# A change to a kernel

A Trainium2 kernel in raw Bass. Each change is traced through the code before it is run; then its result is given, and at the end why.

## The inputs

From the reference program:

~~~python
kernel_name = 'mk_decoder_postln_d1_seqx_r2_d645f7'
~~~

The reference program's inputs, by name, type and shape:

~~~text
x: float32 [32, 100, 512]
ctx_1024: float32 [32, 722, 512]
L0_attn_Wq: float32 [512, 512]
L0_attn_Wk: float32 [512, 512]
L0_attn_Wv: float32 [512, 512]
L0_attn_Wo: float32 [512, 512]
L0_attn_bo: float32 [512]
L0_attn_w: float32 [16]
L0_attn_v: float32 [16]
L0_xattn_Wq: float32 [512, 512]
L0_xattn_bq: float32 [512]
L0_xattn_Wk: float32 [512, 512]
L0_xattn_bk: float32 [512]
L0_xattn_Wv: float32 [512, 512]
L0_xattn_bv: float32 [512]
L0_xattn_Wo: float32 [512, 512]
L0_xattn_bo: float32 [512]
L0_ffn_w_gate: int32 [1536, 512]
L0_ffn_w_up: int32 [1536, 512]
L0_ffn_w_down: int32 [512, 1536]
~~~

## The kernel

This version passes the check below. Parts that the changes do not touch are left out, as marked.

~~~python
from contextlib import ExitStack
import concourse.bass as bass
from concourse import mybir
B, T, S, D, H = 32, 100, 722, 512, 16
HD = D // H
F = 1536
P = 128
KD = D // P
KF = F // P
N = B * T
GT = 640
NG = N // GT
TT = GT // P
# ... lines 14 to 31 left out
def wait_apart(eng, sem, value, passed):
    wait(eng, sem, value)
    eng.sem_inc(passed, 1)
# ... lines 35 to 38 left out
def products(pe, out, terms, chunks, lhs, rhs):
    last = None
    for k in range(chunks):
        for n, (a, b) in enumerate(terms):
            last = pe.matmul(out, lhs(a, k), rhs(b, k),
                             start=(k == 0 and n == 0), stop=(k == chunks - 1 and n == len(terms) - 1))
# ... lines 45 to 51 left out
def split_weights(raws, targets, staging, sem_loaded, sem_high, sem_low, present=0):
# ... lines 53 to 55 left out
    def load(sp, which=every):
# ... lines 57 to 60 left out
    def high(act, which=every, chunks=range(KD)):
        for n in which:
            for k in chunks:
                wait(act, sem_loaded[n % 2], loaded(n))
                act.activation(targets[n][0][:, k, :], staging[n % 2][:, k, :], ACT.Copy).then_inc(sem_high, 1)
    def low(dve, which=every, chunks=range(KD)):
        for n in which:
            for k in chunks:
# ... lines 69 to 73 left out
def phase_qkv(nc, sem, xT, wq, wk, wv, w, v, q_d, k_d, v_d, rhat_d):
    UNITS = 2 * KD * 2 + TT
    RING = 7
    assert UNITS % RING == 0
    with ExitStack() as ctx:
        def sb(name, shape, dt=F32):
            return ctx.enter_context(nc.sbuf_tensor("A_" + name, shape, dt))
        W = [Split(sb, n, [P, KD, D]) for n in ("wq", "wk", "wv")]
        staging = [sb(f"wstage{i}", [P, KD, D]) for i in range(2)]
# ... lines 83 to 85 left out
        vo = [sb(f"v{i}", [P, TT, D]) for i in range(2)]
# ... lines 87 to 92 left out
        x_loaded, x_high, x_low = sem("A_x_loaded"), sem("A_x_high"), sem("A_x_low")
        unit_done, passed = sem("A_unit_done"), sem("A_passed")
# ... lines 95 to 112 left out
        def groups(eng, body):
            body(0, 0)
            body(1, 1)
            with eng.Fori(1, NG // 2) as i:
                for k in range(2):
                    body(2 * i + k, k)
            body(NG - 1, (NG - 1) % 2)
        def unit_out(u, par):
# ... lines 121 to 123 left out
            return vo[par][:, u - 16, :], ps[u % RING][:, 0:D]
        with nc.Block() as block:
# ... lines 126 to 129 left out
            def _(sp):
                x_cols = xT.rearrange("(k p) t -> p k t", p=P)
                def load_x(g):
                    sp.dma_start(xraw[:, :, :], x_cols[:, :, col(g * GT, GT)]).then_inc(x_loaded, 16)
                def store(g, par):
                    for n, dst in ((0, q_d), (1, k_d)):
                        wait_apart(sp, act_out, g * ACTS + 4 * (n + 1), passed)
                        wait_apart(sp, dve_out, g * DVES + 4 * (n + 1), passed)
                        sp.dma_start(dst.rearrange("(m p) t -> p m t", p=P)[:, :, col(g * GT, GT)],
                                     qk[par][n][:, :, :]).then_inc(stored[par], 16)
                    wait_apart(sp, act_out, (g + 1) * ACTS, passed)
                    wait_apart(sp, dve_out, (g + 1) * DVES, passed)
# ... lines 142 to 149 left out
                def body(g, par):
                    if not later(g):
                        return
                    sp.wait_ge(x_low, g)
                    load_x(g)
                    store(g - 1, 1 - par)
# ... lines 156 to 158 left out
                store(NG - 1, (NG - 1) % 2)
                sp.wait_ge(rhat_stored, 16)
                sp.wait_ge(stored[0], 48 * ((NG + 1) // 2))
                sp.wait_ge(stored[1], 48 * (NG // 2))
            @block.gpsimd
            def _(pool):
                def body(g, par):
                    if not later(g):
                        pool.iota(dist_i[:, :], [[-1, T]], base=0, channel_multiplier=1).then_inc(consts, 1)
                        return
                    pool.wait_ge(x_loaded, 16 * g + 16)
                    if not isinstance(g, int) or g > 1:
                        wait_apart(pool, unit_done, (g - 1) * UNITS, passed)
                    pool.tensor_copy(xs[par][0][:, :, :], xraw[:, :, :]).then_inc(x_high, 1)
                    pool.wait_ge(x_high, g)
                    pool.tensor_tensor(xs[par][1][:, :, :], xraw[:, :, :], xs[par][0][:, :, :].bitcast(F32),
                                       ALU.subtract).then_inc(x_low, 1)
# ... lines 176 to 180 left out
            def _(act):
                act.wait_ge(x_loaded, 16)
                for k in range(KD):
                    act.activation(xs[0][0][:, k, :], xraw[:, k, :], ACT.Copy).then_inc(first_high, 1)
# ... lines 185 to 192 left out
                def body(g, par):
                    if not isinstance(g, int) or g > 1:
                        act.wait_ge(stored[par], 24 * (g - par))
                    for u in range(0, UNITS, 2):
                        dst, src = unit_out(u, par)
                        act.wait_ge(unit_done, g * UNITS + u + 1)
                        act.activation(dst, src, ACT.Copy).then_inc(act_out, 1)
                        if not later(g) and u % 4 == 2 and u // 4 < QUADS:
                            table_exp(u // 4)
                groups(act, body)
            @block.vector
            def _(dve):
                dve.wait_ge(x_loaded, 16)
# ... lines 206 to 211 left out
                def table_arguments(m):
# ... lines 213 to 218 left out
                    for h in range(4 * m, 4 * m + 4):
                        dve.tensor_scalar(rhat[:, h, :], dist[:, :], neg_w[:, h:h + 1], vb[:, h:h + 1],
                                          ALU.mult, ALU.add).then_inc(arg_done, 1)
                def table_rest(m):
                    heads, done = rhat[:, 4 * m:4 * m + 4, :], 2 * m
                    dve.wait_ge(arg_exp, m + 2)
                    if m == 0:
                        dve.tensor_scalar(ev[:, :], ev[:, :], 1.0, ISQ, ALU.add, ALU.mult).then_inc(rhat_step, 1)
                    dve.tensor_scalar(heads, heads, 1.0, None, ALU.add).then_inc(arg_done, 1)
# ... lines 228 to 232 left out
                def body(g, par):
                    if not isinstance(g, int) or g > 1:
                        dve.wait_ge(stored[par], 24 * (g - par))
                    for u in range(1, UNITS, 2):
                        dst, src = unit_out(u, par)
                        dve.wait_ge(unit_done, g * UNITS + u + 1)
                        dve.tensor_copy(dst, src).then_inc(dve_out, 1)
                        if not later(g) and u // 4 < QUADS:
                            if u == 1:
                                for m in range(QUADS):
                                    table_arguments(m)
                            if u % 4 == 3:
                                table_rest(u // 4)
                groups(dve, body)
            @block.tensor
            def _(pe):
                def body(g, par):
                    pe.wait_ge(x_low, g + 1)
                    for u in range(UNITS):
                        wait_out(pe, g, u - RING)
                        if not later(g):
                            pe.wait_ge(w_low, KD * (min(u // 8, 2) + 1))
                        x = xs[par]
                        if u < 16:
                            w, m, h = u // 8, u // 2 % 4, u % 2
                            last = products(pe, ps[u % RING][:, 0:HALF], SPLIT, KD,
                                            lambda a, k: W[w][a][:, k, m * P:(m + 1) * P],
                                            lambda b, k: x[b][:, k, h * HALF:(h + 1) * HALF])
                        else:
                            i = u - 16
                            last = products(pe, ps[u % RING][:, 0:D], SPLIT, KD,
                                            lambda a, k: x[a][:, k, i * P:(i + 1) * P],
                                            lambda b, k: W[2][b][:, k, :])
                        last.then_inc(unit_done, 1)
                groups(pe, body)
def phase_self_attention(nc, sem, q_d, k_d, v_d, rhat_d, o_d, next_w, staging):
# ... lines 269 to 271 left out
    with ExitStack() as ctx:
        def sb(name, shape, dt=F32):
            return ctx.enter_context(nc.sbuf_tensor("B_" + name, shape, dt))
        def psum(name):
            return ctx.enter_context(nc.psum_tensor("B_" + name, [P, 512], F32))
        qs = [sb(f"q{i}", [P, QUADS, 2, T]) for i in range(2)]
        kd = [sb(f"kdiag{i}", [P, QUADS, 4, 2, T]) for i in range(2)]
        vs = [sb(f"v{i}", [T, 2, D]) for i in range(2)]
# ... lines 280 to 302 left out
        stored, passed = [sem("B_stored0"), sem("B_stored1")], sem("B_passed")
        def quads(eng, step):
# ... lines 305 to 307 left out
            with eng.Fori(1, PAIRS // 2) as i:
# ... lines 309 to 315 left out
        with nc.Block() as block:
            @block.sync
            def _(sp):
# ... lines 319 to 331 left out
                def load_v(p, par):
                    sp.dma_start(vs[par][:, :, :], v_d[col(p * 2 * T, 2 * T), :].rearrange("(b t) n -> t b n", b=2))\
                      .then_inc(v_loaded[par], 16)
                def store(p, par):
                    wait_apart(sp, o_done, PQ * (p + 1), passed)
# ... lines 337 to 348 left out
                with sp.Fori(0, PAIRS // 2 - 1) as i:
# ... lines 350 to 362 left out
            def _(pool):
# ... lines 364 to 373 left out
                def normalise(n, s):
                    pool.wait_ge(inv_done, n + 1)
                    pool.wait_ge(exp_done, 4 * n + 4)
                    wait(pool, t_done, n - 1)
                    pool.tensor_tensor(pn[s % 2][:, :, :], e[s % 4][:, :, :],
                                       inv[:, s % 4, :].unsqueeze(2).broadcast_to([T, 4, T]), ALU.mult)\
                        .then_inc(norm_done, 1)
                def step(p, par, n, s):
                    if started(n, 2):
                        normalise(n - 2, s - 2)
                quads(pool, step)
                for back in (2, 1):
                    normalise(QUADS * B - back, STEPS - back)
            LAG = 5
            @block.scalar
            def _(act):
# ... lines 390 to 397 left out
                def take_result(p, n, s):
# ... lines 399 to 402 left out
                    act.activation(oo[par][:, :, m, b, :], ps_o[m % 2][:, 0:2 * T].rearrange("p (a t) -> p a t", a=2),
                                   ACT.Copy).then_inc(o_done, 1)
# ... lines 405 to 449 left out
            def _(pe):
# ... lines 451 to 465 left out
                def weighted_sum(p, n, s):
# ... lines 467 to 471 left out
                    for g in range(2):
                        c = (2 * m + g) * 2 * HD
                        last = pe.matmul(ps_o[m % 2][2 * HD * g:2 * HD * (g + 1), 0:2 * T], vs[par][:, b, c:c + 2 * HD],
# ... lines 475 to 489 left out
def phase_norm_and_queries(nc, sem, o_d, x, W, bo, bq, x1_d, cq_d, raws, next_w, staging):
    QU = KD * 2
    with ExitStack() as ctx:
        def sb(name, shape, dt=F32):
            return ctx.enter_context(nc.sbuf_tensor("C_" + name, shape, dt))
        def psum(name):
            return ctx.enter_context(nc.psum_tensor("C_" + name, [P, 512], F32))
        bo_b, bq_c = sb("bo_b", [P, D]), sb("bq_c", [P, KD])
        oraw, os = sb("oraw", [P, KD, GT]), Split(sb, "o", [P, KD, GT])
        xb = sb("xb", [P, TT, D])
        r = [sb(f"r{i}", [P, D]) for i in range(2)]
# ... lines 501 to 505 left out
        x1 = sb("x1", [P, TT, D])
# ... lines 507 to 518 left out
        x_loaded, xb_done = sem("C_x_loaded"), sem("C_xb_done")
# ... lines 520 to 524 left out
        q_stored, passed = sem("C_q_stored"), sem("C_passed")
        def former(n, i):
            return n if i == 0 else n - 1
        with nc.Block() as block:
# ... lines 529 to 531 left out
            def _(sp):
# ... lines 533 to 538 left out
                def load_x(g):
                    if later(g):
                        sp.wait_ge(r_done, TT * g)
                    sp.dma_start(xb[:, :, :], x[col(g * GT, GT), :].rearrange("(i p) n -> p i n", p=P))\
                      .then_inc(x_loaded, 16)
                def store(g):
                    wait_apart(sp, x1_done, TT * (g + 1), passed)
                    sp.dma_start(x1_d[col(g * GT, GT), :].rearrange("(i p) n -> p i n", p=P), x1[:, :, :])\
                      .then_inc(x1_stored, 16)
                def store_q(g):
                    for m in range(KD):
                        for done in (ql_done, qh_done):
                            wait_apart(sp, done, QU * g + 2 * (m + 1), passed)
# ... lines 552 to 556 left out
                sp.dma_start(bo_b[:, :], bo.rearrange("(a n) -> a n", a=1).broadcast_to([P, D])).then_inc(b_loaded, 16)
# ... lines 558 to 563 left out
                def body(g, ahead_x=True, ahead_o=True):
                    store(g + 1)
                    if ahead_x:
                        load_x(g + 2)
                    if ahead_o:
                        load_o(g + 3)
                    store_q(g)
                with sp.Fori(0, NG - 3) as g:
                    body(g)
                body(NG - 3, ahead_o=False)
                body(NG - 2, ahead_x=False, ahead_o=False)
                store_q(NG - 1)
                sp.wait_ge(x1_stored, 16 * NG)
                sp.wait_ge(q_stored, 128 * NG)
            def low_o(eng, g, k):
                eng.wait_ge(o_high, KD * g + k + 1)
                eng.wait_ge(o_loaded[k], 16 * g + 16)
                if later(g):
                    eng.wait_ge(y_done, TT * g)
                eng.tensor_tensor(os[1][:, k, :], oraw[:, k, :], os[0][:, k, :].bitcast(F32),
                                  ALU.subtract).then_inc(o_low, 1)
            @block.gpsimd
            def _(pool):
                pool.memset(minus_half[:, :], -0.5).then_inc(consts, 1)
                pool.memset(ident[:, :], 0.0).then_inc(consts, 1)
                pool.wait_ge(consts, 2)
# ... lines 590 to 605 stand in the diff
                    pool.wait_ge(qf_done, n + 1)
                    if later(g) and u == 0:
                        pool.wait_ge(q_stored, 128 * g)
                    pool.tensor_tensor(qo[1][:, u // 2, u % 2 * HALF:(u % 2 + 1) * HALF], qf[u % 4][:, :],
                                       qo[0][:, u // 2, u % 2 * HALF:(u % 2 + 1) * HALF].bitcast(F32),
                                       ALU.subtract).then_inc(ql_done, 1)
                def body(g, ahead=True):
# ... lines 613 to 619 stand in the diff
                with pool.Fori(1, NG - 2) as g:
                    body(g)
                body(NG - 2, ahead=False)
                for u in range(QU):
                    low_q(NG - 1, u)
            @block.scalar
            def _(act):
                def high_o(g):
                    for k in range(KD):
# ... lines 629 to 631 left out
                        act.activation(os[0][:, k, :], oraw[:, k, :], ACT.Copy).then_inc(o_high, 1)
                def high_x1(g):
                    for i in range(TT):
# ... lines 635 to 638 left out
                        act.activation(x1s[0][:, :, i * P:(i + 1) * P],
                                       ps_t[i % 2][:, :].rearrange("p (k c) -> p k c", k=KD), ACT.Copy)\
                           .then_inc(th_done, 1)
                def high_q(g):
                    for u in range(QU):
# ... lines 644 to 646 left out
                        act.activation(qo[0][:, u // 2, u % 2 * HALF:(u % 2 + 1) * HALF], qf[u % 4][:, :], ACT.Copy)\
                           .then_inc(qh_done, 1)
                def body(g, ahead=True):
                    high_x1(g)
                    if ahead:
                        high_o(g + 2)
                    high_q(g)
# ... lines 654 to 659 left out
                with act.Fori(1, NG - 2) as g:
                    body(g)
                body(NG - 2, ahead=False)
                high_x1(NG - 1)
                high_q(NG - 1)
            @block.vector
            def _(dve):
                def normalise(n, i, s):
                    dve.wait_ge(rstd_done, n + 1)
                    dve.tensor_scalar(x1[:, i, :], r[s][:, :], mv[s][:, 0:1], rstd[s][:, 0:1],
                                      ALU.subtract, ALU.mult).then_inc(x1_done, 1)
                def norm_tile(g, i):
                    n, s = TT * g + i, i % 2
                    dve.wait_ge(y_done, n + 1)
                    dve.wait_ge(xb_done, n + 1)
                    wait(dve, x1_done, former(n, i))
                    dve.tensor_tensor(r[s][:, :], ps_y[s][:, :], xb[:, i, :], ALU.add).then_inc(r_done, 1)
                    dve.wait_ge(r_done, n + 1)
                    dve.bn_stats(stats[s][:, :], r[s][:, :]).then_inc(stat_done, 1)
                    wait_apart(dve, stat_done, n + 1, passed)
                    dve.bn_aggr(mv[s][:, :], stats[s][:, :]).then_inc(mv_done, 1)
                    dve.wait_ge(mv_done, n + 1)
                    dve.tensor_scalar(var_eps[s][:, :], mv[s][:, 1:2], EPS, None, ALU.add).then_inc(eps_done, 1)
                    if later(g) and i == 1:
                        dve.wait_ge(x1_stored, 16 * g)
                    if i:
                        normalise(n - 1, i - 1, 1 - s)
                    if i == TT - 1:
                        normalise(n, i, s)
                def low_x1(g, i):
                    n = TT * g + i
                    dve.wait_ge(t_done, n + 1)
                    dve.wait_ge(th_done, n + 1)
                    dve.tensor_tensor(x1s[1][:, :, i * P:(i + 1) * P],
# ... lines 694 to 727 stand in the diff
                    if i == 0:
                        pe.wait_ge(o_low, KD * (g + 1))
                    n = TT * g + i
                    wait(pe, r_done, former(n, i))
# ... lines 732 to 750 left out
                def body(g):
                    for i in range(TT):
                        transpose_x1(g, i)
                        project_o(g + 1, i)
                    if not later(g):
                        pe.wait_ge(w_low, 2 * KD)
                    project_q(g)
# ... lines 758 to 762 left out
                with pe.Fori(1, NG - 1) as g:
                    body(g)
                for i in range(TT):
                    transpose_x1(NG - 1, i)
                project_q(NG - 1)
def phase_cross_attention(nc, sem, ctxT, cq_d, W, bk, bv, o_d):
    ST = -(-S // P)
    LAST = S - (ST - 1) * P
    KC = (S // 2 + 1, S // 2 - 1)
    SH = S // 2
    PAIRS = H // 2
    KU = 2 * QUADS
    U = KU + ST
    assert U <= H
    with ExitStack() as ctx:
        def sb(name, shape, dt=F32):
            return ctx.enter_context(nc.sbuf_tensor("D_" + name, shape, dt))
        craw = [sb(f"craw{i}", [P, S]) for i in range(2)]
        cs = [Split(sb, f"ctx{i}", [P, KD, S]) for i in range(2)]
        ks = [sb(f"keys{i}", [P, PAIRS, S], F32R) for i in range(2)]
        vs = [sb(f"values{i}", [P, ST, D]) for i in range(2)]
        qs = sb("queries", [P, PAIRS, 2, 2, T], F32R)
        e = [sb(f"e{i}", [T, ST * P]) for i in range(4)]
        pT = [sb(f"pT{i}", [P, ST, QT]) for i in range(2)]
        oo = [sb(f"o{i}", [P, QUADS, 2 * T]) for i in range(2)]
        bk_c, bv_c = sb("bk_c", [P, KD]), sb("bv_c", [P, KD])
        neg_max, rowsum, inv = (sb(n, [T, 4]) for n in ("neg_max", "rowsum", "inv"))
        ident = sb("ident", [P, P])
        ps_s = [ctx.enter_context(nc.psum_tensor(f"D_ps_s{i}", [P, 1024], F32)) for i in range(2)]
        ps_t = [ctx.enter_context(nc.psum_tensor(f"D_ps_t{i}", [P, 512], F32)) for i in range(2)]
        ps_p = [ctx.enter_context(nc.psum_tensor(f"D_ps_p{i}", [P, 512], F32)) for i in range(2)]
        b_loaded, consts = sem("D_b_loaded"), sem("D_consts")
        c_loaded = [sem("D_c_loaded0"), sem("D_c_loaded1")]
        c_high, c_low = sem("D_c_high"), sem("D_c_low")
        q_loaded = [sem("D_q_loaded0"), sem("D_q_loaded1")]
        u_done, kh_done, kl_done, v_done = sem("D_u_done"), sem("D_kh_done"), sem("D_kl_done"), sem("D_v_done")
        s_done, max_done, exp_done = sem("D_s_done"), sem("D_max_done"), sem("D_exp_done")
        inv_done, norm_done, t_done = sem("D_inv_done"), sem("D_norm_done"), sem("D_t_done")
        taken, pv_done, o_done = sem("D_taken"), sem("D_pv_done"), sem("D_o_done")
        stored, passed = [sem("D_stored0"), sem("D_stored1")], sem("D_passed")
        def both_banks(s):
            t = ps_s[s % 2][0:T, :]
            return bass.AP(t.tensor, t.offset, [list(t.ap[0]), [513, 2], [1, SH]])
        def batches(eng, step):
# ... lines 807 to 809 left out
            with eng.Fori(1, B // 2 - 1) as i:
# ... lines 811 to 817 left out
            return (u + u // 4) % 2
        def bank_of_quad(h):
            return (h + h // 4 + 1) % 2 if h < U else 1
        def unit_here(b, h):
            return h < U and not (isinstance(b, int) and b == B - 1)
# ... lines 823 to 835 stand in the diff
                            c_rows[bass.ds(b, 1), :, k, :].rearrange("a p t -> (a p) t")
                        sp.dma_start(craw[k % 2][:, :], src).then_inc(c_loaded[k % 2], 16)
                def load_q(b, half):
                    g = slice(PAIRS // 2 * half, PAIRS // 2 * (half + 1))
# ... lines 840 to 844 left out
                                             q_rows[:, j, g, a, col(b * T, T)]).then_inc(q_loaded[half], 16)
                def store(b, par):
                    wait_apart(sp, o_done, QUADS * (b + 1), passed)
                    for r in range(4):
# ... lines 849 to 858 stand in the diff
                load_ctx(1)
                def body(b, par, first, last):
                    if not first:
                        sp.wait_ge(s_done, H * b)
                        load_q(b, 1)
                    if not last:
                        load_ctx(b + 2)
                    if not first:
                        store(b - 1, 1 - par)
                    if not (isinstance(b, int) and b == B - 1):
                        sp.wait_ge(s_done, H * b + H // 2)
                        load_q(b + 1, 0)
                body(0, 0, True, False)
                body(1, 1, False, False)
                with sp.Fori(1, B // 2 - 1) as i:
# ... lines 874 to 881 left out
            def _(pool):
# ... lines 883 to 887 left out
                for i in range(4):
                    pool.memset(e[i][:, S:ST * P], 0.0).then_inc(consts, 1)
                for i in range(2):
                    pool.memset(vs[i][:, ST - 1, :], 0.0).then_inc(consts, 1)
                def split(b, par):
                    for k in range(KD):
                        n = KD * b + k
                        if k == 0:
                            wait(pool, u_done, U * (b - 1))
                        wait_apart(pool, c_loaded[k % 2], 32 * b + 16 * (k // 2) + 16, passed)
                        pool.tensor_copy(cs[par][0][:, k, :], craw[k % 2][:, :]).then_inc(c_high, 1)
                        pool.wait_ge(c_high, n + 1)
                        pool.tensor_tensor(cs[par][1][:, k, :], craw[k % 2][:, :],
                                           cs[par][0][:, k, :].bitcast(F32), ALU.subtract).then_inc(c_low, 1)
                pool.wait_ge(c_low, KD)
                split(1, 1)
                with pool.Fori(1, B // 2) as i:
# ... lines 905 to 908 left out
            def key_cols(u):
                return (0, KC[0]) if u % 2 == 0 else (KC[0], S)
            @block.scalar
            def _(act):
                def unit(b, par, u):
# ... lines 914 to 923 left out
                    rows = P if i < ST - 1 else LAST
                    if i == 0:
                        wait(act, pv_done, QUADS * (b - 1))
                    act.activation(vs[par][0:rows, i, :], ps_p[bank(u)][0:rows, 0:D], ACT.Copy).then_inc(v_done, 1)
                def take_tiles(b, h):
                    n, quad = H * b + h, QUADS * b + h // 4
                    for half in range(2):
# ... lines 931 to 933 left out
                        act.activation(pT[h // 4 % 2][:, 3 * half:3 * half + 3, h % 4 * T:(h % 4 + 1) * T],
                                       ps_t[half][:, 0:3 * T].rearrange("p (a t) -> p a t", a=3),
                                       ACT.Copy).then_inc(taken, 1)
                def exps(n, h):
# ... lines 938 to 941 left out
                    act.activation(e[h % 4][:, 0:S].rearrange("p (a b) -> p a b", a=2), both_banks(h), ACT.Exp,
                                   bias=neg_max[:, h % 4:h % 4 + 1],
                                   accum_out=rowsum[:, h % 4:h % 4 + 1]).then_inc(exp_done, 1)
                def step(b, par, h):
                    exps(H * b + h, h)
                    if unit_here(b, h):
                        unit(b + 1, 1 - par, h)
                    if started(H * b + h, 2):
# ... lines 950 to 956 stand in the diff
                act.wait_ge(consts, 9)
                for u in range(U):
                    unit(0, 0, u)
                batches(act, step)
# ... lines 961 to 963 left out
            def _(dve):
                def unit(b, par, u):
# ... lines 966 to 968 left out
                    for i, (pair, rows, low_rows) in enumerate(key_rows(u)):
# ... lines 970 to 973 left out
                        dve.scalar_tensor_tensor(
                            ks[par][low_rows, pair, c0:c1], ps_p[bank(u)][rows, 0:c1 - c0], bk_c[rows, u // 2:u // 2 + 1],
                            ks[par][rows, pair, c0:c1].bitcast(F32), ALU.add, ALU.subtract).then_inc(kl_done, 1)
# ... lines 977 to 981 left out
                def normalise(n, h):
                    dve.wait_ge(exp_done, n + 1)
                    wait(dve, norm_done, n - 3)
                    dve.reciprocal(inv[:, h % 4:h % 4 + 1], rowsum[:, h % 4:h % 4 + 1]).then_inc(inv_done, 1)
                    dve.wait_ge(inv_done, n + 1)
                    dve.tensor_scalar(e[h % 4][:, 0:S], e[h % 4][:, 0:S], inv[:, h % 4:h % 4 + 1], None, ALU.mult)\
                       .then_inc(norm_done, 1)
                def take_result(b, par, m, at):
# ... lines 990 to 992 left out
                    dve.tensor_scalar(oo[par][:, m, :], ps_p[bank_of_quad(at)][:, 0:2 * T], bv_c[:, m:m + 1], None, ALU.add)\
                       .then_inc(o_done, 1)
                def step(b, par, h):
# ... lines 996 to 999 left out
                    if started(n, 1):
                        normalise(n - 1, h - 1)
                    if h % 4 == 0 and started(n, 8):
                        if h > 4:
                            take_result(b, par, h // 4 - 2, h - 1)
                        else:
                            take_result(b - 1, 1 - par, QUADS - 2 + h // 4, (h - 1) % H)
# ... lines 1007 to 1013 stand in the diff
                dve.wait_ge(b_loaded, 32)
                dve.wait_ge(consts, 9)
                for u in range(U):
                    unit(0, 0, u)
                batches(dve, step)
                normalise(H * B - 1, H - 1)
# ... lines 1020 to 1022 left out
            def _(pe):
                def unit_read(b, u):
                    if 0 <= u < KU:
                        pe.wait_ge(kl_done, 2 * (KU * b + u + 1))
                    else:
                        wait(pe, v_done, ST * b + max(u - KU + 1, 0))
                def unit(b, par, u):
# ... lines 1030 to 1034 left out
                    c = cs[par]
# ... lines 1036 to 1040 left out
                    else:
                        i = u - KU
                        rows = P if i < ST - 1 else LAST
                        last = products(pe, ps_p[bank(u)][0:rows, 0:D], SPLIT, KD,
# ... lines 1045 to 1047 left out
                def scores(b, par, n, h):
# ... lines 1049 to 1054 left out
                    for half, (c0, c1) in enumerate(((0, KC[0]), (S - KC[0], S))):
# ... lines 1056 to 1069 left out
                def weighted_sum(b, par, m, at):
                    quad = QUADS * b + m
                    pe.wait_ge(taken, 8 * quad + 8)
                    if m == 0:
                        pe.wait_ge(v_done, ST * (b + 1))
                    out = ps_p[bank_of_quad(at)]
                    for i in range(ST):
                        for g in range(2):
                            c = (2 * m + g) * 2 * HD
                            last = pe.matmul(out[2 * HD * g:2 * HD * (g + 1), 0:2 * T], vs[par][:, i, c:c + 2 * HD],
                                             pT[m % 2][:, i, 2 * T * g:2 * T * (g + 1)],
                                             start=(i == 0), stop=(i == ST - 1), tile_position=(0, 2 * HD * g))
                    last.then_inc(pv_done, 1)
                def step(b, par, h):
# ... lines 1084 to 1087 left out
                    if h % 4 == 3 and started(n, 7):
                        if isinstance(b, int) and b == B - 1:
                            pe.wait_ge(v_done, ST * B)
# ... lines 1091 to 1107 left out
def phase_feed_forward(nc, sem, o_d, x1_d, wo, bo, w_gate, w_up, w_down, out):
    PIECES = 3 * KD
    SLOTS = 4
    with ExitStack() as ctx:
        def sb(name, shape, dt=F32):
            return ctx.enter_context(nc.sbuf_tensor("E_" + name, shape, dt))
        def psum(name):
            return ctx.enter_context(nc.psum_tensor("E_" + name, [P, 512], F32))
# ... lines 1116 to 1121 left out
        wos = Split(sb, "wo", [P, KD, D])
        acts = Split(sb, "acts", [P, KD, GT])
        oraw = sb("oraw", [P, KD, GT])
        x2 = sb("x2", [P, TT, D])
        x1b = [sb(f"x1b{i}", [P, D]) for i in range(2)]
        bo_b = sb("bo_b", [P, D])
        gated = [sb(f"gated{i}", [P, HALF]) for i in range(2)]
        r = {n: sb("r_" + n, [P, D]) for n in "ab"}
# ... lines 1130 to 1133 left out
        y = [sb(f"y{i}", [P, D]) for i in range(2)]
# ... lines 1135 to 1159 left out
        stored, passed = [sem("E_stored0"), sem("E_stored1")], sem("E_passed")
# ... lines 1161 to 1163 left out
        def groups(eng, body):
            body(0)
            with eng.Fori(1, NG - 1) as g:
# ... lines 1167 to 1174 left out
        def place(t, n):
            return t[:, n, :] if n < 2 * KD else t[:, n, :].rearrange("p (a n) -> p a n", n=D)
        with nc.Block() as block:
            @block.sync
            def _(sp):
# ... lines 1180 to 1198 left out
                sp.dma_start(x2[:, 0:KD, :], wo.rearrange("(k p) n -> p k n", p=P)).then_inc(wo_loaded, 16)
                sp.dma_start(bo_b[:, :], bo.rearrange("(a n) -> a n", a=1).broadcast_to([P, D])).then_inc(b_loaded, 16)
# ... lines 1201 to 1203 left out
                for n in range(PIECES):
# ... lines 1205 to 1207 left out
                    sp.dma_start(slot.rearrange("p (a n) -> p a n", n=D) if n >= 2 * KD else slot, piece(n))\
# ... lines 1209 to 1212 left out
                with sp.If(sp.value_load(inexact[0:1, 0:1], min_val=0, max_val=1) == 1):
                    for n in range(PIECES):
                        sp.wait_ge(int_done, PIECES + n)
                        sp.dma_start(w_int[:, 0, :].rearrange("p (a n) -> p a n", n=D) if n >= 2 * KD else
                                     w_int[:, 0, :], piece(n)).then_inc(again_loaded, 16)
                load_o(1)
                def body(g, ahead=True):
                    for i in range(TT):
                        load_x1(g + 1, i)
                        if i == 0 and ahead:
                            load_o(g + 2)
                        store(g, i)
                body(0)
                with sp.Fori(1, NG - 2) as g:
                    body(g)
                body(NG - 2, ahead=False)
                for i in range(TT):
                    store(NG - 1, i)
                sp.wait_ge(stored[0], 16 * ((TT + 1) // 2) * NG)
                sp.wait_ge(stored[1], 16 * (TT // 2) * NG)
            @block.gpsimd
            def _(pool):
# ... lines 1235 to 1240 left out
                def add_bias(g, i):
                    pool.wait_ge(x1_loaded[i % 2], 16 * slot_count(g, i) + 16)
                    pool.tensor_tensor(x1b[i % 2][:, :], x1b[i % 2][:, :], bo_b[:, :], ALU.add).then_inc(x1b_done, 1)
# ... lines 1244 to 1256 left out
                def body(g):
                    low_h(g)
                    for i in range(TT):
                        add_bias(g + 1, i)
                        rstd_of("b", TT * g + i)
                        rstd_of("a", TT * (g + 1) + i)
                for i in range(TT):
                    add_bias(0, i)
# ... lines 1265 to 1269 left out
                low_h(NG - 1)
                for i in range(TT):
                    rstd_of("b", TT * (NG - 1) + i)
            @block.scalar
            def _(act):
                def high_o(g):
# ... lines 1276 to 1278 left out
                    for k in range(KD):
                        act.activation(acts[0][:, k, :], oraw[:, k, :], ACT.Copy).then_inc(o_high, 1)
                def high_x2(g, i):
                    act.wait_ge(t_done, TT * g + i + 1)
                    act.activation(acts[0][:, :, i * P:(i + 1) * P],
                                   ps_t[i % 2][:, :].rearrange("p (k c) -> p k c", k=KD), ACT.Copy)\
                       .then_inc(th_done, 1)
                def silu_and_high(g):
                    def high(u):
                        c, h = unit(u)
                        act.wait_ge(h_done, HU * g + u + 1)
                        act.activation(hs[0][:, c, h * HALF:(h + 1) * HALF], gated[u % 2][:, :], ACT.Copy)\
                           .then_inc(hh_done, 1)
                    for u in range(HU):
# ... lines 1293 to 1297 left out
                        if u == 0:
                            high_x2(g, TT - 1)
# ... lines 1300 to 1303 left out
                act.activation(wos[0][:, :, :], x2[:, 0:KD, :], ACT.Copy).then_inc(wo_high, 1)
                high_o(0)
                def convert(n, source, tile, ready):
                    act.wait_ge(*ready)
                    act.activation(place(tile, n), source.rearrange("p (a n) -> p a n", n=D) if n >= 2 * KD else source,
                                   ACT.Copy).then_inc(int_done, 1)
# ... lines 1310 to 1316 stand in the diff
                    for n in range(PIECES):
                        convert(n, w_int[:, 0, :], w_f32, (again_loaded, 16 * n + 16))
                    act.wait_ge(int_done, 2 * PIECES)
                act.sem_inc(w_ready, 1)
                def body(g):
                    silu_and_high(g)
                    high_o(g + 1)
                    for i in range(TT - 1):
                        high_x2(g + 1, i)
                groups(act, body)
                silu_and_high(NG - 1)
            @block.vector
            def _(dve):
                def add_and_stats(name, n, add):
                    wait(dve, norm_done[name], n)
                    add(r[name][:, :]).then_inc(sum_done[name], 1)
                    dve.wait_ge(sum_done[name], n + 1)
                    dve.bn_stats(stats[name][:, :], r[name][:, :]).then_inc(stat_done[name], 1)
                    wait_apart(dve, stat_done[name], n + 1, passed)
                    dve.bn_aggr(mv[name][:, :], stats[name][:, :]).then_inc(mv_done[name], 1)
                    dve.wait_ge(mv_done[name], n + 1)
                    dve.tensor_scalar(var_eps[name][:, :], mv[name][:, 1:2], EPS, None, ALU.add)\
                       .then_inc(eps_done[name], 1)
                def normalise(name, n, dst):
                    dve.wait_ge(rstd_done[name], n + 1)
                    dve.tensor_scalar(dst, r[name][:, :], mv[name][:, 0:1], rstd[name][:, 0:1],
                                      ALU.subtract, ALU.mult).then_inc(norm_done[name], 1)
                def second_sum(g, i):
# ... lines 1345 to 1347 left out
                    add_and_stats("a", n, lambda dst: dve.tensor_tensor(dst, ps_y[:, :], x1b[i % 2][:, :], ALU.add))
                def third_sum(g, i):
                    n = TT * g + i
                    dve.wait_ge(d_done, n + 1)
                    add_and_stats("b", n, lambda dst: dve.scalar_tensor_tensor(
                        dst, ps_d[:, :], FSCALE, x2[:, i, :], ALU.mult, ALU.add))
                def third_norm(g, i):
                    wait(dve, stored[i % 2], 16 * slot_count(g, i))
                    normalise("b", TT * g + i, y[i % 2][:, :])
                def low_o(g):
                    for k in range(KD):
                        dve.wait_ge(o_high, KD * g + k + 1)
                        dve.wait_ge(o_loaded, 16 * g + 16)
                        dve.tensor_tensor(acts[1][:, k, :], oraw[:, k, :], acts[0][:, k, :].bitcast(F32),
                                          ALU.subtract).then_inc(o_low, 1)
                def low_x2(g, i):
                    n = TT * g + i
                    dve.wait_ge(t_done, n + 1)
                    dve.wait_ge(th_done, n + 1)
                    dve.tensor_tensor(acts[1][:, :, i * P:(i + 1) * P],
                                      ps_t[i % 2][:, :].rearrange("p (k c) -> p k c", k=KD),
                                      acts[0][:, :, i * P:(i + 1) * P].bitcast(F32), ALU.subtract)\
                       .then_inc(tl_done, 1)
                def gate(g):
                    for u in range(HU):
# ... lines 1373 to 1377 left out
                        if u == 0:
                            low_x2(g, TT - 1)
                def body(g):
                    gate(g)
                    low_o(g + 1)
                    for i in range(TT):
                        third_sum(g, i)
                        second_sum(g + 1, i)
                        third_norm(g, i)
                        normalise("a", TT * (g + 1) + i, x2[:, i, :])
                        if i:
                            low_x2(g + 1, i - 1)
                dve.wait_ge(wo_high, 1)
                dve.wait_ge(wo_loaded, 16)
                dve.tensor_tensor(wos[1][:, :, :], x2[:, 0:KD, :], wos[0][:, :, :].bitcast(F32), ALU.subtract)\
                   .then_inc(wo_low, 1)
                dve.wait_ge(wo_low, 1)
                low_o(0)
                for n in range(PIECES):
                    dve.wait_ge(int_loaded[n % SLOTS], 16 * (n // SLOTS) + 16)
                    dve.tensor_reduce(biggest[:, n:n + 1], w_int[:, n % SLOTS, :], AX.X, ALU.max,
# ... lines 1399 to 1407 stand in the diff
                dve.tensor_scalar(inexact[:, :], biggest_all[:, :], EXACT, None, ALU.is_gt).then_inc(flagged, 1)
                groups(dve, body)
                gate(NG - 1)
                for i in range(TT):
                    third_sum(NG - 1, i)
                    third_norm(NG - 1, i)
            @block.tensor
            def _(pe):
# ... lines 1416 to 1422 left out
                def transpose_x2(g, i):
# ... lines 1424 to 1426 left out
                    for k in range(KD):
                        last = pe.transpose(ps_t[i % 2][:, k * P:(k + 1) * P], x2[:, i, k * P:(k + 1) * P],
                                            ident[:, :])
                    last.then_inc(t_done, 1)
                def feed_forward(w, view):
# ... lines 1432 to 1447 left out
                    def down(g, i):
# ... lines 1449 to 1454 left out
                        products(pe, ps_d[:, :], ((0, 0), (1, 0)), KF,
                                 lambda a, k: view(hs[a][:, k, i * P:(i + 1) * P]),
                                 lambda a, k: w[:, 2 * KD + k // 3, k % 3 * D:(k % 3 + 1) * D]).then_inc(d_done, 1)
                    def body(g):
                        gate_and_up(g)
                        for i in range(TT):
                            down(g, i)
                            project_o(g + 1, i)
                            if i:
                                transpose_x2(g + 1, i - 1)
                    groups(pe, body)
                    gate_and_up(NG - 1)
                    for i in range(TT):
                        down(NG - 1, i)
# ... lines 1469 to 1481 left out
def build_decoder(nc, x, xT, ctxT, a_wq, a_wk, a_wv, a_wo, a_bo, a_w, a_v,
                  x_wq, x_bq, x_wk, x_bk, x_wv, x_bv, x_wo, x_bo, w_gate, w_up, w_down, out):
    with ExitStack() as ctx:
        def sem(name):
            return ctx.enter_context(nc.semaphore(name))
        def dram(name, shape):
            return nc.dram_tensor(name, shape, F32, kind="Internal").ap()
        q_d, k_d, v_d = dram("self_q", [D, N]), dram("self_k", [D, N]), dram("self_v", [N, D])
        o_d, x1_d = dram("self_o", [D, N]), dram("x1", [N, D])
        cq_d, co_d = dram("cross_q", [2, D, N]), dram("cross_o", [D, N])
        rhat_d = dram("rhat", [T, H * T])
        def weights(held, names):
            return [Split(lambda n, shape, dt: held.enter_context(nc.sbuf_tensor(n, shape, dt)), n, [P, KD, D])
                    for n in names]
        phase_qkv(nc, sem, xT, a_wq, a_wk, a_wv, a_w, a_v, q_d, k_d, v_d, rhat_d)
        with ExitStack() as outer:
            cross_w = weights(outer, ("cross_wk", "cross_wv"))
            with ExitStack() as inner:
                norm_w = weights(inner, ("self_wo", "cross_wq"))
                staging = [inner.enter_context(nc.sbuf_tensor(f"wstage{i}", [P, KD, D], F32)) for i in range(2)]
# ... lines 1502 to 1506 left out
def kernel(x, ctx_1024, L0_attn_Wq, L0_attn_Wk, L0_attn_Wv, L0_attn_Wo, L0_attn_bo, L0_attn_w, L0_attn_v,
# ... lines 1508 to 1514 left out
    tokens = np.asarray(x).reshape(N, D)
# ... lines 1516 to 1532 left out
    args["out"] = nc.dram_tensor("out_0", [N, D], F32, kind="ExternalOutput").ap()
    build_decoder(nc, **args)
    r = run_bass_kernel_spmd(nc, [arrays], core_ids=[0])
    return r.results[0]["out_0"].reshape(B, T, D)
~~~

## The check

Each version is built for the chip and then run in the instruction-level simulator with its race detector on. The run must end, and the outputs must be finite and agree with the reference within bounds. A version can fail by a data race, a semaphore race, a deadlock, NaN or inf, wrong values, a read of memory that it has not written, or a refusal by the build. The simulator fills memory that was never written with NaN and refuses most reads of bytes that still belong to an earlier tile.

## Change 1, to the kernel above

~~~diff
--- before.py
+++ after.py
@@ -590,16 +590,21 @@
                 pool.affine_select(out=ident[:, :], in_=ident[:, :], compare_op=ALU.not_equal, fill=1.0,
                                    base=0, pattern=[[-1, P]], channel_multiplier=1).then_inc(consts, 1)
                 pool.wait_ge(b_loaded, 32)
+                def add_bias(g, i):
+                    if i == 0:
+                        pool.wait_ge(x_loaded, 16 * g + 16)
+                    pool.tensor_tensor(xb[:, i, :], xb[:, i, :], bo_b[:, :], ALU.add).then_inc(xb_done, 1)
                 def norms(g):
+                    add_bias(g, 0)
+                    add_bias(g, 1)
                     for i in range(TT):
                         n, s = TT * g + i, i % 2
-                        if i == 0:
-                            pool.wait_ge(x_loaded, 16 * g + 16)
-                        pool.tensor_tensor(xb[:, i, :], xb[:, i, :], bo_b[:, :], ALU.add).then_inc(xb_done, 1)
                         pool.wait_ge(eps_done, n + 1)
                         wait(pool, x1_done, former(n, i))
                         pool.tensor_tensor(rstd[s][:, :], var_eps[s][:, :], minus_half[:, :], ALU.pow)\
                             .then_inc(rstd_done, 1)
+                        if i + 2 < TT:
+                            add_bias(g, i + 2)
                 def low_q(g, u):
                     n = QU * g + u
                     pool.wait_ge(qh_done, n + 1)
@@ -613,7 +618,7 @@
                     norms(g + 1)
                     for u in range(QU):
                         low_q(g, u)
-                        if ahead and u % 2 == 0:
+                        if ahead and u % 2 == 0 and u // 2 < KD // 2:
                             low_o(pool, g + 2, u // 2)
                 norms(0)
                 body(0)
@@ -694,34 +699,38 @@
                                       ps_t[i % 2][:, :].rearrange("p (k c) -> p k c", k=KD),
                                       x1s[0][:, :, i * P:(i + 1) * P].bitcast(F32), ALU.subtract)\
                        .then_inc(tl_done, 1)
-                def scale_q(g):
+                def scale_q(g, ahead=True):
                     for u in range(QU):
+                        if ahead and u % 2 == 0 and u // 2 >= KD // 2:
+                            low_o(dve, g + 2, u // 2)
                         n = QU * g + u
                         dve.wait_ge(q_done, n + 1)
                         wait(dve, ql_done, n - 3)
                         dve.tensor_scalar(qf[u % 4][:, :], ps_q[u % 4][:, 0:HALF], bq_c[:, u // 2:u // 2 + 1], ISQ,
                                           ALU.add, ALU.mult).then_inc(qf_done, 1)
-                def body(g):
+                def body(g, ahead=True):
                     for i in range(TT):
                         low_x1(g, i)
                         norm_tile(g + 1, i)
-                    scale_q(g)
+                    scale_q(g, ahead)
                 low_w(dve, [0])
                 for k in range(KD):
                     low_o(dve, 0, k)
                 low_w(dve, [1])
                 for i in range(TT):
+                    if i == TT - 1:
+                        for k in range(KD):
+                            low_o(dve, 1, k)
                     norm_tile(0, i)
-                for k in range(KD):
-                    low_o(dve, 1, k)
                 dve.wait_ge(b_loaded, 32)
                 body(0)
                 low_w(dve, [2, 3])
-                with dve.Fori(1, NG - 1) as g:
+                with dve.Fori(1, NG - 2) as g:
                     body(g)
+                body(NG - 2, ahead=False)
                 for i in range(TT):
                     low_x1(NG - 1, i)
-                scale_q(NG - 1)
+                scale_q(NG - 1, ahead=False)
             @block.tensor
             def _(pe):
                 def project_o(g, i):
@@ -823,13 +832,16 @@
         def started(n, back):
             return not (isinstance(n, int) and n < back)
         with nc.Block() as block:
+            spare = vs[1][:, :, :].rearrange("p a n -> p (a n)")
+            first_raw = [craw[0][:, :], craw[1][:, :], spare[:, 0:S], spare[:, S:2 * S]]
+            assert 2 * S <= (ST - 1) * D
             @block.sync
             def _(sp):
                 c_rows = ctxT.rearrange("b (k p) t -> b p k t", p=P)
                 o_rows = o_d.rearrange("(m p) t -> p m t", p=P)
                 q_rows = cq_d.rearrange("a (g j r) t -> r j g a t", j=2, r=HD)
-                def load_ctx(b, chunks=range(KD)):
-                    for k in chunks:
+                def load_ctx(b):
+                    for k in range(KD):
                         n = KD * b + k
                         wait(sp, c_low, n - 1)
                         src = c_rows[b, :, k, :] if isinstance(b, int) else \
@@ -849,10 +861,10 @@
                         sp.dma_start(o_rows[HD * r:HD * r + HD, :, col(b * T, T)],
                                      oo[par][HD * r:HD * r + HD, :, (r % 2) * T:(r % 2) * T + T])\
                           .then_inc(stored[par], 16)
-                load_ctx(0, (0, 1))
+                for k in range(KD):
+                    sp.dma_start(first_raw[k], c_rows[0, :, k, :]).then_inc(c_loaded[k % 2], 16)
                 sp.dma_start(bk_c[:, :], bk).then_inc(b_loaded, 16)
                 sp.dma_start(bv_c[:, :], bv).then_inc(b_loaded, 16)
-                load_ctx(0, (2, 3))
                 sp.wait_ge(consts, 2)
                 load_q(0, 0)
                 load_q(0, 1)
@@ -950,7 +962,7 @@
                         take_tiles(b, h - 2)
                 def high_ctx(k):
                     act.wait_ge(c_loaded[k % 2], 16 * (k // 2) + 16)
-                    act.activation(cs[0][0][:, k, :], craw[k % 2][:, :], ACT.Copy).then_inc(c_high, 1)
+                    act.activation(cs[0][0][:, k, :], first_raw[k], ACT.Copy).then_inc(c_high, 1)
                 for k in range(KD):
                     high_ctx(k)
                 act.wait_ge(b_loaded, 32)
@@ -1007,7 +1019,7 @@
                 def low_ctx(k):
                     dve.wait_ge(c_high, k + 1)
                     dve.wait_ge(c_loaded[k % 2], 16 * (k // 2) + 16)
-                    dve.tensor_tensor(cs[0][1][:, k, :], craw[k % 2][:, :], cs[0][0][:, k, :].bitcast(F32),
+                    dve.tensor_tensor(cs[0][1][:, k, :], first_raw[k], cs[0][0][:, k, :].bitcast(F32),
                                       ALU.subtract).then_inc(c_low, 1)
                 for k in range(KD):
                     low_ctx(k)
@@ -1310,7 +1322,7 @@
                 for n in range(PIECES):
                     convert(n, w_int[:, n % SLOTS, :], w_f32r, (int_loaded[n % SLOTS], 16 * (n // SLOTS) + 16))
                     if n in (3, 5, 7, 9):
-                        high_x2(0, (n - 3) // 2)
+                        high_x2(0, n // 2 - 1)
                 act.wait_ge(flagged, 1)
                 act.wait_ge(int_done, PIECES)
                 with act.If(act.value_load(inexact[0:1, 0:1], min_val=0, max_val=1) == 1):
@@ -1399,9 +1411,10 @@
                                       apply_absolute_value=True).then_inc(int_max, 1)
                     if n in (1, 3, 5, 7, 9):
                         second_sum(0, n // 2)
-                        normalise("a", n // 2, x2[:, n // 2, :])
-                        if n > 1:
-                            low_x2(0, n // 2 - 1)
+                    if n in (2, 4, 6, 8, 10):
+                        normalise("a", n // 2 - 1, x2[:, n // 2 - 1, :])
+                        if n > 2:
+                            low_x2(0, n // 2 - 2)
                 dve.wait_ge(int_max, PIECES)
                 dve.tensor_reduce(biggest1[:, :], biggest[:, :], AX.X, ALU.max).then_inc(all_max, 1)
                 dve.wait_ge(all_max, 2)
~~~

### Trace

1. The diff, in order.
- Phase C pool: `add_bias` runs two tiles ahead of `norms` (`xb`, `x_loaded`, `xb_done`).
- Phase C pool `body`: `low_o(pool, g + 2, ...)` is kept for k = 0, 1 only.
- Phase C dve: `scale_q` takes `low_o(dve, g + 2, k)` for k = 2, 3. `low_o(dve, 1, k)` moves before `norm_tile(0, 4)`. The loop end becomes `Fori(1, NG - 2)` plus `body(NG - 2, ahead=False)`.
- Phase D: `spare` and `first_raw` over `craw[0]`, `craw[1]` and `vs[1]`. `load_ctx` loses `chunks`. Batch 0 is loaded by four bare DMAs on `c_loaded[k % 2]`. `high_ctx` and `low_ctx` read `first_raw[k]`.
- Phase E: `high_x2(0, n // 2 - 1)` on act; on dve `normalise` and `low_x2` move to even n.

2. `add_bias`. TT = 5. The pool order is adds 0, 1, pow 0, add 2, pow 1, add 3, pow 2, add 4, pow 3, pow 4. That is five adds per group in order 0..4, so `dve.wait_ge(xb_done, n + 1)` still means tile n. `x_loaded >= 16 * g + 16` precedes the first add. The DMA that refills `xb` waits for `r_done >= TT * g`, which is after every read of the former group. No add waits on anything that a pow of its own group supplies, so no cycle arises.

3. Trip counts of `low_o`. NG = 3200 / 640 = 5. Pool covers g + 2 = 2 in `body(0)` and 3, 4 in `Fori(1, 3)`, with none in `body(3)`. Dve now covers 2 in `body(0)`, 3 and 4 in `Fori(1, 3)`, none in `body(3, ahead=False)` and none in the final `scale_q`. Each of these groups gets two increments from pool and two from dve, four in all, as `pe.wait_ge(o_low, KD * (g + 1))` needs.

4. Can increments of the next group meet that PE wait? `low_o` for a later g waits for `y_done >= TT * g`, which PE reaches only after it has passed its wait `KD * g`. The groups therefore do not mix at PE. Within a group, though, dve's k = 2 (before u = 4) is reached with only `ql_done >= QU * g` awaited, at u = 3, and nothing puts it after pool's k = 0 or k = 1. A wait at an intermediate `o_low` value would be ambiguous. The wait in `load_o` is among lines 533 to 538, left out, so this remains open.

5. The early `low_o(dve, 1, k)`. It waits for `y_done >= 5`, so PE must finish `project_o(0, 4)`. That one waits for `r_done >= former(4, 4)` = 3, and dve has issued `norm_tile` 0 to 3 by then. It also needs act's `high_o(1)` and sp's `load_o(1)`, whose prologue places are left out. The printed loop order (store g+1, load x g+2, load o g+3) suggests `load_o(1)` stands before `store(0)`. No cycle is visible in printed lines.

6. The space behind `spare`. ST = 6 and D = 512, so `vs[1]` has 3072 columns. `first_raw[2]` is 0..721 and `first_raw[3]` is 722..1443. The pool memset of `vs[1][:, ST - 1, :]` starts at 2560, so it is disjoint, and the assertion 1444 <= 2560 holds. Act writes values of batch 1 into `vs[1]` only after PE units, which need `c_low` of that batch, later than the four batch-0 `low_ctx` reads. The bytes are safe.

7. The semaphores of the four batch-0 DMAs. Before, `load_ctx(0, ...)` ran `wait(sp, c_low, n - 1)` before each chunk. For k = 2 this was `c_low >= 1`: chunk 0 had been loaded, seen by act and dve, and read before DMA 2 could increment `c_loaded[0]`. For k = 3 it was `c_low >= 2`, with the same effect on `c_loaded[1]`.

Now the code is `for k in range(KD): sp.dma_start(first_raw[k], ...).then_inc(c_loaded[k % 2], 16)` with no wait at all. DMAs 0 and 2 are both in flight on `c_loaded[0]`, and DMAs 1 and 3 on `c_loaded[1]`.

8. Does some wait ask for the intermediate value? `high_ctx(0)` has `act.wait_ge(c_loaded[0], 16 * (0 // 2) + 16)` = 16, and `high_ctx(1)` has `c_loaded[1] >= 16`. Totals reach 32 on each. The value 16 can be made by DMA 2 alone, or by a mixture such as 10 engine completions of DMA 0 and 6 of DMA 2. The Trainium skill, in its DMA page, says that up to 16 engines each add one as they finish, that completion is not FIFO per issuing engine, and that two DMAs in flight sharing one semaphore let such a wait pass before the first has fully landed.

Could issue order on sp save it? By the same page, it does not. Could another wait on the path save it? `high_ctx(0)` has only this wait before `act.activation(cs[0][0][:, 0, :], first_raw[0], ...)`. `low_ctx(0)` waits for `c_high >= 1`, which follows from the same wait, and again for `c_loaded[0] >= 16`. Neither closes it. The destinations differ, but the counter does not. This is a semaphore race on every build, since the two DMAs are unordered by construction. Its consequence would be a read of `craw[0]` while its DMA writes.

9. Phase D afterwards. `load_ctx(1)` waits for `c_low` 3 and up, so chunks 0 and 1 are consumed before `craw` is refilled. Waits from `32 * b + 16` on are then reached with the earlier loads complete. `b_loaded` is awaited at its total of 32 only.

10. Phase E. For n = 3, 5, 7, 9 both expressions give 0, 1, 2, 3, so act is unchanged. On dve the sums are at n = 1, 3, 5, 7, 9, normalisations 0..4 at n = 2, 4, 6, 8, 10, and `low_x2` 0..3 at n = 4, 6, 8, 10. Sum i + 1 follows normalisation i, as `norm_done` demands. Act's `high_x2(0, 0)` after convert 3 needs normalisation 0 at dve n = 2, whose piece is in an initial slot. `high_x2(0, 3)` after convert 9 needs normalisation 3 at n = 8; piece 8 reuses slot 0, freed by convert 4. No cycle is seen.

11. Weighing. The shared `c_loaded` counters with a wait at 16 while 32 are in flight are certain and fully printed. The `o_low` split is a possible second fault of the same kind, earlier in the program but resting on unseen lines. Space, shapes, operand rules and the phase E schedule hold. The forecast is that the race detector rejects this version over a semaphore wait that different DMA increments can meet. A report as a data race on `craw[0]` is the less likely wording.

Verdict before the run: it fails with a semaphore race (chance of passing: 6 in 100).

### Result

The version failed with a semaphore race.

~~~text
SemaphoreRace: Activation (I-6237) waits for semaphore $175 D_c_loaded0 >= 16, which can be met by SP (I-5744) (incremented it to 16) and also by SP (I-5746) (incremented it to 32): on hardware the wait may pass after either.
~~~

## Trying a fix

Steps 7 and 8 already found this fault: I-5744 and I-5746 are the batch 0 loads of chunks 0 and 2, and I-6237 is `high_ctx(0)` waiting for 16. The repair must separate counters within each pair. Step 4's open `o_low` split gets a fixed increment order, as the same slip is likely there.

~~~diff
--- before.py
+++ after.py
@@ -703,4 +703,5 @@
                     for u in range(QU):
                         if ahead and u % 2 == 0 and u // 2 >= KD // 2:
+                            dve.wait_ge(o_low, KD * (g + 2) + u // 2)
                             low_o(dve, g + 2, u // 2)
                         n = QU * g + u
@@ -836,4 +837,5 @@
             first_raw = [craw[0][:, :], craw[1][:, :], spare[:, 0:S], spare[:, S:2 * S]]
             assert 2 * S <= (ST - 1) * D
+            first_loaded = [(c_loaded[0], 16), (c_loaded[1], 16), (b_loaded, 64), (b_loaded, 64)]
             @block.sync
             def _(sp):
@@ -863,5 +865,5 @@
                           .then_inc(stored[par], 16)
                 for k in range(KD):
-                    sp.dma_start(first_raw[k], c_rows[0, :, k, :]).then_inc(c_loaded[k % 2], 16)
+                    sp.dma_start(first_raw[k], c_rows[0, :, k, :]).then_inc(first_loaded[k][0], 16)
                 sp.dma_start(bk_c[:, :], bk).then_inc(b_loaded, 16)
                 sp.dma_start(bv_c[:, :], bv).then_inc(b_loaded, 16)
@@ -907,5 +909,5 @@
                         if k == 0:
                             wait(pool, u_done, U * (b - 1))
-                        wait_apart(pool, c_loaded[k % 2], 32 * b + 16 * (k // 2) + 16, passed)
+                        wait_apart(pool, c_loaded[k % 2], 32 * b + 16 * (k // 2), passed)
                         pool.tensor_copy(cs[par][0][:, k, :], craw[k % 2][:, :]).then_inc(c_high, 1)
                         pool.wait_ge(c_high, n + 1)
@@ -962,9 +964,9 @@
                         take_tiles(b, h - 2)
                 def high_ctx(k):
-                    act.wait_ge(c_loaded[k % 2], 16 * (k // 2) + 16)
+                    act.wait_ge(*first_loaded[k])
                     act.activation(cs[0][0][:, k, :], first_raw[k], ACT.Copy).then_inc(c_high, 1)
                 for k in range(KD):
                     high_ctx(k)
-                act.wait_ge(b_loaded, 32)
+                act.wait_ge(b_loaded, 64)
                 act.wait_ge(consts, 9)
                 for u in range(U):
@@ -1019,10 +1021,10 @@
                 def low_ctx(k):
                     dve.wait_ge(c_high, k + 1)
-                    dve.wait_ge(c_loaded[k % 2], 16 * (k // 2) + 16)
+                    dve.wait_ge(*first_loaded[k])
                     dve.tensor_tensor(cs[0][1][:, k, :], first_raw[k], cs[0][0][:, k, :].bitcast(F32),
                                       ALU.subtract).then_inc(c_low, 1)
                 for k in range(KD):
                     low_ctx(k)
-                dve.wait_ge(b_loaded, 32)
+                dve.wait_ge(b_loaded, 64)
                 dve.wait_ge(consts, 9)
                 for u in range(U):
~~~

Each `c_loaded` now gets one batch 0 load, with later increments held behind `c_low`; chunks 2 and 3 share `b_loaded` with the biases, awaited only at the total of 64. Pool's thresholds drop by 16 to match. The `o_low` waits add no visible cycle, since pool reaches chunks 0 and 1 from `scale_q` units 0 to 2. The main risk is a left-out wait in phase C or D that the new counts do not suit. Chance of passing: 77 in 100.

The patched version passed the check.

The run confirms the split of the `c_loaded` counts, the total of 64 on `b_loaded` and the pool thresholds lowered by 16; nothing ran on a chip. The fault is cured and all four first loads stay in flight, but with more order than needed: chunk 2 now also waits for chunk 3 and both biases. The plan said that the repair must separate the counters within each pair; that is too strict, since waits for the total of 32 on each shared `c_loaded` would also be unambiguous. The `o_low` wait rested on a guess at the left-out `load_o`, so its need is not proven.

## Why change 1 failed

For DMAs in flight together on one semaphore, only a wait for the total of all of them shows, by that semaphore, that any one has landed. The Trainium skill's DMA page gives the ground: up to 16 engines add one each, and completion is not FIFO per issuing engine. Before the change, `wait(sp, c_low, n - 1)` in `load_ctx` kept these loads apart. On a chip, `high_ctx(0)` could read unlanded bytes of `craw[0]` (not run).

The trace in hindsight. The forecast was right. Steps 7 and 8 decided it. The counts for `add_bias`, `low_o` with NG = 5, the `spare` columns and phase E recount correctly.

Step 4's doubt about `o_low` is not settled by the printed lines. The printed PE wait asks only for the group's total `KD * (g + 1)`, and the failing run's message names only a wait of phase D. The patched version fixes the order with a wait of its own, so its pass does not show whether the split was sound without it. The wait in `load_o` stays unseen. Step 5 inferred the place of `load_o(1)` from printed order; the pass shows no deadlock in the simulator.

To carry over. When a change issues DMAs together that a wait used to separate, list which share a semaphore and look for any wait below the total in flight. Separate destination buffers do not make a shared counter unambiguous.
